# A change to a kernel

A Trainium2 kernel in raw Bass for eight cores. Each change is traced through the code before it is run; then its result is given, and at the end why.

## The inputs

From the reference program:

~~~python
kernel_name = 'mk_seq_preln_d1_jaxref_1024_644334'
def setup_inputs(seed: int = 0):
    np.random.seed(seed)
    _w = jnp.asarray
    def _L0_attn_setup():
        import jax, jax.numpy as jnp
        import numpy as np
        B, S, D = (4, 4096, 1024)
        key = jax.random.key(seed)
        ks = jax.random.split(key, 7)
        scale = 1.0 / np.sqrt(D)
        return {'x': jax.random.normal(ks[0], (B, S, D), dtype=jnp.float32), 'Wk': jax.random.normal(ks[1], (D, D), dtype=jnp.float32) * scale, 'bk': jax.random.normal(ks[2], (D,), dtype=jnp.float32) * scale, 'Wv': jax.random.normal(ks[3], (D, D), dtype=jnp.float32) * scale, 'bv': jax.random.normal(ks[4], (D,), dtype=jnp.float32) * scale, 'Wq': jax.random.normal(ks[5], (D, D), dtype=jnp.float32) * scale, 'bq': jax.random.normal(ks[6], (D,), dtype=jnp.float32) * scale}
    _L0_attn_in = _L0_attn_setup()
    def _L0_ffn_setup():
        import jax, jax.numpy as jnp
        import numpy as np
        MODEL_DIM = 1024
        HIDDEN = 2048
        NUM_GROUPS = 2
        EXPERTS_PER_GP = 4
        NUM_EXPERTS = NUM_GROUPS * EXPERTS_PER_GP
        TOP_K = 2
        B, T = (2, 2048)
        def _swiglu(x):
            a, b = jnp.split(x, 2, axis=-1)
            return jax.nn.silu(a) * b
        key = jax.random.key(seed)
        ks = jax.random.split(key, 7)
        s = 0.02
        return {'x': jax.random.normal(ks[0], (B, T, MODEL_DIM), jnp.float32), 'w_in': jax.random.normal(ks[1], (HIDDEN * 2, MODEL_DIM), jnp.float32) * s, 'w_out': jax.random.normal(ks[2], (MODEL_DIM, HIDDEN), jnp.float32) * s, 'w1': jax.random.normal(ks[3], (HIDDEN * 2, MODEL_DIM), jnp.float32) * s, 'w2': jax.random.normal(ks[4], (NUM_EXPERTS, MODEL_DIM, HIDDEN), jnp.float32) * s, 'wg': jax.random.normal(ks[5], (NUM_GROUPS, MODEL_DIM), jnp.float32) * s, 'we': jax.random.normal(ks[6], (NUM_EXPERTS, MODEL_DIM), jnp.float32) * s, 'gb': jnp.zeros((NUM_GROUPS,), jnp.float32), 'eb': jnp.zeros((NUM_EXPERTS,), jnp.float32)}
    _L0_ffn_in = _L0_ffn_setup()
    _d = {
        "L0_attn_x": _L0_attn_in["x"],
        "L0_attn_Wk": _L0_attn_in["Wk"],
        "L0_attn_bk": _L0_attn_in["bk"],
        "L0_attn_Wv": _L0_attn_in["Wv"],
        "L0_attn_bv": _L0_attn_in["bv"],
        "L0_attn_Wq": _L0_attn_in["Wq"],
        "L0_attn_bq": _L0_attn_in["bq"],
        "L0_ffn_w_in": _L0_ffn_in["w_in"],
        "L0_ffn_w_out": _L0_ffn_in["w_out"],
        "L0_ffn_w1": _L0_ffn_in["w1"],
        "L0_ffn_w2": _L0_ffn_in["w2"],
        "L0_ffn_wg": _L0_ffn_in["wg"],
        "L0_ffn_we": _L0_ffn_in["we"],
        "L0_ffn_gb": _L0_ffn_in["gb"],
        "L0_ffn_eb": _L0_ffn_in["eb"],
    }
    _x0 = _d["L0_attn_x"]
    _d["L0_attn_x"] = jax.random.normal(jax.random.fold_in(jax.random.key(seed), 1), (4, 8192, 1024), dtype=_x0.dtype)
    del _x0
    return _d
~~~

## The kernel

This version passes the check below. Parts that the changes do not touch are left out, as marked.

~~~python
import math
from collections import deque
from contextlib import ExitStack
import numpy as np
import ml_dtypes
import concourse.bass as bass
import concourse.mybir as mybir
from concourse.bass_utils import run_bass_kernel_spmd
F32 = mybir.dt.float32
BF16 = mybir.dt.bfloat16
I32 = mybir.dt.int32
ALU = mybir.AluOpType
ACTF = mybir.ActivationFunctionType
AX = mybir.AxisListType
BF = ml_dtypes.bfloat16
D = 1024
# ... lines 17 to 21 left out
C0 = 1.0 / 32.0
CLASSES = ((0, 1), (0, 2), (0, 3), (1, 3), (1, 2), (2, 3),
           (4, 5), (4, 6), (4, 7), (5, 7), (5, 6), (6, 7))
def _chunkmaj(a, p=128):
    R, C = a.shape
    return np.ascontiguousarray(
        a.reshape(R // p, p, C).transpose(1, 0, 2).reshape(p, (R // p) * C)
# ... lines 29 to 44 stand in the diff
    c = 1.0 / (N * math.sqrt(D))
    g[0, :] = c
    g[1:512, :] = math.sqrt(2.0) * np.cos(angn[1:512, :]) * c
    g[512, :] = alt[0:512] * c
    g[513:1024, :] = -math.sqrt(2.0) * np.sin(angn[1:512, :]) * c
    return {
        "ft": _chunkmaj(ft.astype(np.float32).astype(BF)),
        "gmat": _chunkmaj(g.astype(np.float32).astype(BF)),
        "ident": np.eye(128, dtype=np.float32),
        "ltri": np.triu(np.ones((128, 128), dtype=np.float32)),
# ... lines 55 to 58 left out
def build_nc(T=4096, TP=4096):
    assert T == 4096 and TP == 4096
    NT = T // 128
    NPT = TP // 128
    nc = bass.Bass("TRN2", target_bir_lowering=False)
    x_d = nc.dram_tensor("x", [T, D], F32, kind="ExternalInput")
    xp_d = nc.dram_tensor("xp", [TP, D], F32, kind="ExternalInput")
    mask_d = nc.dram_tensor("mask", [128, 1], F32, kind="ExternalInput")
    wk_d = nc.dram_tensor("Wk", [128, 8 * D], F32, kind="ExternalInput")
    wv_d = nc.dram_tensor("Wv", [128, 8 * D], F32, kind="ExternalInput")
    wq_d = nc.dram_tensor("Wq", [128, 8 * D], F32, kind="ExternalInput")
# ... lines 70 to 76 stand in the diff
    wia_d = nc.dram_tensor("w_inT_a", [16, 128, D], F32, kind="ExternalInput")
    wib_d = nc.dram_tensor("w_inT_b", [16, 128, D], F32, kind="ExternalInput")
    w1a_d = nc.dram_tensor("w1T_a", [16, 128, D], F32, kind="ExternalInput")
    w1b_d = nc.dram_tensor("w1T_b", [16, 128, D], F32, kind="ExternalInput")
    wo_d = nc.dram_tensor("w_outT", [128, 16 * D], F32, kind="ExternalInput")
    w2_d = nc.dram_tensor("w2T", [NE, 128, 16 * D], F32, kind="ExternalInput")
    wg_d = nc.dram_tensor("wgT", [128, 80], F32, kind="ExternalInput")
    gb_d = nc.dram_tensor("gbeb", [128, 10], F32, kind="ExternalInput")
    out_d = nc.dram_tensor("out", [T, D], F32, kind="ExternalOutput")
    x1s_d = nc.dram_tensor("x1s", [T, D], F32)
    hi_d = nc.dram_tensor("hi_s", [T, D], BF16)
    hs_d = nc.dram_tensor("hs_s", [NT, 128, 16, 128], BF16)
    y0_d = nc.dram_tensor("y0_s", [T, D], F32)
    rec_d = nc.dram_tensor("rec_s", [T, 16], F32)
    PE, DVE, ACT, SP, PL = nc.tensor, nc.vector, nc.scalar, nc.sync, nc.gpsimd
    with ExitStack() as glob:
        sem = lambda name: glob.enter_context(nc.semaphore(name))
        def at(name, kb, shape, dt):
            return nc.alloc_sbuf_tensor_at(name, shape, dt, offset=SB0 + int(kb * 1024))
        cofs = [204 * 1024]
        def cst(name, shape, dt):
            n = shape[1] * (2 if dt == BF16 else 4)
            o = cofs[0]
            cofs[0] += (n + 31) // 32 * 32
            assert SB0 + cofs[0] <= 229368
            return nc.alloc_sbuf_tensor_at(name, shape, dt, offset=SB0 + o)
        id_b = cst("id_b", [128, 128], BF16)
        lt_b = cst("lt_b", [128, 128], BF16)
        one_b = cst("one_b", [128, 128], BF16)
# ... lines 106 to 113 stand in the diff
        wg_b = cst("wg_b", [128, 80], BF16)
        gbb = cst("gbb", [128, 10], F32)
        stats = cst("stats", [128, 12], F32)
        aggr = cst("aggr", [128, 4], F32)
        rcol = cst("rcol", [128, 4], F32)
        nrm = cst("nrm", [128, 4], F32)
        qsc = cst("qsc", [128, 4], F32)
        st2 = cst("st2", [128, 12], F32)
        ag2 = cst("ag2", [128, 4], F32)
        rc2 = cst("rc2", [128, 4], F32)
        fl = cst("fl", [128, 8], I32)
        code = cst("code", [128, 4 * NT], I32)
        pos_i = cst("pos_i", [128, NT], I32)
        tok_i = cst("tok_i", [128, NT], I32)
        P = [glob.enter_context(nc.psum_tensor(f"P{i}", [128, D], F32)) for i in range(4)]
        hiT = at("hiT", 0, [128, 8 * T], BF16)
        hiT3 = hiT.ap().rearrange("p (dc n) -> p dc n", dc=8)
        s_cst = sem("s_cst")
        s_ini = sem("s_ini")
        CST = 128
        DVE.memset(one_b[:, :], 1.0)
        DVE.memset(eps_c[:, :], 1e-5)
        DVE.memset(negc[:, :], -C0)
        DVE.drain()
        DVE.engine_nop().then_inc(s_ini, 1)
        ACT.wait_ge(s_ini, 1)
# ... lines 140 to 146 stand in the diff
        sv_mt = sem("sv_mt")
        st_o = sem("st_o")
        sc_cc = sem("sc_cc")
        sx = [sem(f"sx{i}") for i in range(6)]
        cnt_sp = {0: 0, 1: 0, 2: 0, 3: 0}
        ld_need = {}
        ss = [sem(f"ss{i}") for i in range(2)]
        st_f = sem("st_f")
        sc_f = sem("sc_f")
# ... lines 156 to 158 left out
        sv_ln = sem("sv_ln")
# ... lines 160 to 169 left out
        st_m = sem("st_m")
        sc_m = sem("sc_m")
# ... lines 172 to 186 left out
        with ExitStack() as stA:
            wtk_b = at("wtk_b", 64, [128, 8 * D], BF16)
            wtv_b = at("wtv_b", 80, [128, 8 * D], BF16)
            wtq_b = at("wtq_b", 96, [128, 8 * D], BF16)
            ps_tr, ps_kv, ps_q, ps_id = P
            psA16 = ps_tr[:, 0:512].bitcast(BF16)
            psB16 = ps_tr[:, 512:1024].bitcast(BF16)
            xf = at("xf", 144, [128, 4 * D], F32)
            xln_b = at("xln_b", 160, [128, 2 * D], BF16)
# ... lines 196 to 275 stand in the diff
                PL.dma_start(wg_b[:, :], wg_d[:, :]).then_inc(s_cst, 16)
# ... lines 277 to 284 stand in the diff
                GTOT = NPT + NT
                def xsrc(g):
                    return xf[:, (g % 4) * D:(g % 4 + 1) * D]
                def sp_load(g):
                    if g >= 4:
                        SP.wait_ge(sv_td, g - 3)
                    ap = xp_t[g] if g < NPT else x_t[g - NPT]
# ... lines 292 to 295 left out
                def d_stats(g):
# ... lines 297 to 299 left out
                    DVE.drain()
                    DVE.bn_aggr(aggr[:, 2 * (g % 2):2 * (g % 2) + 2], stats[:, :])
                    DVE.drain()
                    DVE.engine_nop().then_inc(sv_st, 1)
                def a_lnexp(g):
                    r = g % 2
                    ACT.wait_ge(sv_st, g + 1)
                    if g >= 2:
                        ACT.wait_ge(sv_ln, g - 1)
                    ACT.activation(rcol[:, 2 * r + 1:2 * r + 2], aggr[:, 2 * r + 1:2 * r + 2],
                                   ACTF.Ln, bias=eps_c[:, 0:1])
                    ACT.drain()
                    ACT.activation(rcol[:, 2 * r:2 * r + 1], rcol[:, 2 * r + 1:2 * r + 2],
                                   ACTF.Exp, scale=-0.5)
                    ACT.drain()
                    ACT.activation(m2c[:, r:r + 1], aggr[:, 2 * r:2 * r + 1], ACTF.Identity,
                                   scale=rcol[:, 2 * r:2 * r + 1], bias=negc[:, 0:1])
                    ACT.drain()
                    ACT.nop().then_inc(sc_ln, 1)
                def d_apply(g):
                    r = g % 2
                    DVE.wait_ge(sc_ln, g + 1)
                    if g < NPT:
                        dst = xln_all[:, g * D:(g + 1) * D]
                    else:
                        t = g - NPT
                        if t >= 2:
                            DVE.wait_ge(st_xT, t - 1)
                        dst = xln_b[:, r * D:(r + 1) * D]
                    DVE.tensor_scalar(dst, xsrc(g), rcol[:, 2 * r:2 * r + 1], m2c[:, r:r + 1],
                                      ALU.mult, ALU.subtract)
                    DVE.drain()
                    DVE.engine_nop().then_inc(sv_ln, 1)
                    if g < NPT:
                        DVE.engine_nop().then_inc(sv_td, 1)
                def ln_chain(g):
# ... lines 336 to 361 stand in the diff
                    mi.then_inc(st_mt, 1)
                    DVE.wait_ge(st_mt, r + 1)
                    DVE.tensor_copy(
                        m_sb.ap().rearrange("p (q n) -> p q n", q=8)[:, r + 1:8, r * 128:(r + 1) * 128],
                        b[:, 0:(7 - r) * 128].rearrange("p (q n) -> p q n", n=128)).then_inc(sv_mt, 1)
                def p_trX(t):
                    PE.wait_ge(sv_ln, NPT + t + 1)
# ... lines 369 to 373 left out
                    for cc in range(8):
                        mi = PE.matmul(ps_kv[:, cc * 128:(cc + 1) * 128],
                                       xl[:, cc * 128:(cc + 1) * 128], id_b[:, :],
                                       start=True, stop=True)
                    mi.then_inc(st_xT, 1)
                def a_evacX(t):
# ... lines 380 to 382 left out
                    ACT.copy(xT_b[:, (t % 2) * D:(t % 2 + 1) * D], ps_kv[:, :]).then_inc(sc_xT, 1)
                def _pj(ps, xt, wt, dc, h):
                    return PE.matmul(ps[:, 512 * h:512 * (h + 1)],
# ... lines 386 to 388 left out
                def p_projK(t):
                    PE.wait_ge(sc_xT, t + 1)
                    xt = xT_b[:, (t % 2) * D:(t % 2 + 1) * D]
                    for dc in range(8):
                        for h in range(2):
                            mi = _pj(ps_kv, xt, wtk_b, dc, h)
                    mi.then_inc(st_k, 1)
                def p_projQ(t, h):
# ... lines 397 to 399 left out
                    for dc in range(8):
                        mi = _pj(ps_q, xt, wtq_b, dc, h)
                    if h == 1:
                        mi.then_inc(st_q, 1)
                def a_evacK(t):
# ... lines 405 to 407 left out
                    ACT.copy(kvs_b[:, 0:D], ps_kv[:, :]).then_inc(sc_k, 1)
                def p_projV(t):
                    if t == 0:
                        PE.wait_ge(sv_cr, 1)
                    elif t == 1:
                        PE.wait_ge(sc_v, 2)
                    elif t >= 2:
                        PE.wait_ge(sv_x1, t - 1)
                    xt = xT_b[:, (t % 2) * D:(t % 2 + 1) * D]
                    for h in range(2):
                        for dc in range(8):
                            mi = _pj(ps_id, xt, wtv_b, dc, h)
                        mi.then_inc(st_v, 1)
                def a_evacV(t):
                    for h in range(2):
# ... lines 423 to 429 stand in the diff
                    DVE.tensor_mul(t4, pa[:, 512:1024], pb[:, 0:512])
                    if half is not None:
                        DVE.wait_ge(*half)
# ... lines 433 to 442 stand in the diff
                    if t >= 2:
                        DVE.wait_ge(st_cm, t - 1)
                    cmul(kv_b[:, (t % 2) * D:(t % 2 + 1) * D],
                         kvs_b[:, 0:D], kvs_b[:, D:2 * D], (sc_v, 2 * t + 2))
                    DVE.engine_nop().then_inc(sv_kv, 1)
                def p_cum(t):
                    PE.wait_ge(sv_kv, t + 1)
# ... lines 450 to 457 left out
                    for h in range(2):
                        PE.matmul(ps_tr[:, 512 * h:512 * (h + 1)], e127[:, :],
                                  cqs_b[:, 512 * h:512 * (h + 1)], start=True, stop=False)
                        mi = PE.matmul(ps_tr[:, 512 * h:512 * (h + 1)], lt_b[:, :],
                                       kv[:, 512 * h:512 * (h + 1)], start=False, stop=True)
                    mi.then_inc(st_cm, 1)
                def a_evacCQ(t):
                    ACT.wait_ge(st_cm, t + 1)
                    ACT.wait_ge(st_q, t + 1)
                    if t >= 1:
                        ACT.wait_ge(sv_q1, t)
                    ACT.copy(cqs_b[:, 0:D], ps_tr[:, :]).then_inc(sc_cc, 1)
                    ACT.copy(cq2_b[:, :], ps_q[:, :]).then_inc(sc_cq, 1)
                def d_queried(t):
                    DVE.wait_ge(sc_cc, t + 1)
                    DVE.wait_ge(sc_cq, t + 1)
# ... lines 474 to 480 stand in the diff
                    if t >= 1:
                        ACT.wait_ge(sv_sc, t)
                    ACT.activation(sq_f[:, :], qd_b[:, :], ACTF.Square, accum_out=nrm[:, 0:1])
                    ACT.drain()
                    ACT.activation(nrm[:, 1:2], nrm[:, 0:1], ACTF.Ln)
                    ACT.drain()
                    ACT.activation(nrm[:, 2:3], nrm[:, 1:2], ACTF.Exp, scale=0.5)
                    ACT.drain()
                    ACT.nop().then_inc(sc_nm, 1)
                def d_qsc(t):
                    r = 2 * (t % 2)
                    DVE.wait_ge(sc_nm, t + 1)
                    DVE.tensor_scalar(nrm[:, 3:4], nrm[:, 2:3], 1e-9, None, ALU.add)
                    DVE.drain()
                    DVE.reciprocal(qsc[:, r:r + 1], nrm[:, 3:4])
                    DVE.drain()
                    DVE.tensor_scalar(qsc[:, r + 1:r + 2], qsc[:, r:r + 1], -1.0, None, ALU.mult)
                    DVE.drain()
                    DVE.engine_nop().then_inc(sv_sc, 1)
                def p_trQ(t):
                    PE.wait_ge(sv_q1, t + 1)
                    PE.wait_ge(sc_cq, t + 1)
                    for cc in range(8):
                        mi = PE.transpose(psA16[:, cc * 128:(cc + 1) * 128],
                                          qd_b[:, cc * 128:(cc + 1) * 128], id_b[:, :])
                    mi.then_inc(st_qT, 1)
                def a_evacQn(t):
# ... lines 508 to 510 left out
                    ACT.copy(qT_b[:, :], psA16).then_inc(sc_qT, 1)
                def p_idft(t):
# ... lines 513 to 519 left out
                    for h in range(2):
                        for i, fc in enumerate((0, 1, 4, 5)):
                            fc += 2 * h
                            mi = PE.matmul(ps_id[:, 512 * h:512 * (h + 1)],
# ... lines 524 to 526 left out
                    mi.then_inc(st_id, 1)
                def d_x1(t):
                    g = NPT + t
# ... lines 530 to 535 left out
                    ev = ps_id[:, 0:512].rearrange("p (o n) -> p o n", o=1).broadcast_to((128, 2, 512))
                    od = ps_id[:, 512:1024]
                    DVE.scalar_tensor_tensor(x1.rearrange("p (o n) -> p o n", o=2), ev,
                                             qsc[:, r:r + 1],
                                             xsrc(g).rearrange("p (o n) -> p o n", o=2),
                                             ALU.mult, ALU.add)
                    DVE.drain()
                    DVE.scalar_tensor_tensor(x1[:, 0:512], od, qsc[:, r:r + 1], x1[:, 0:512],
                                             ALU.mult, ALU.add)
                    DVE.scalar_tensor_tensor(x1[:, 512:1024], od, qsc[:, r + 1:r + 2],
                                             x1[:, 512:1024], ALU.mult, ALU.add)
                    DVE.drain()
# ... lines 548 to 552 left out
                a_lnexp(0)
                d_stats(1)
                ntile = [0]
                def ln_step():
                    pt = ntile[0]
                    ntile[0] += 1
                    sp_load(pt + 3)
                    d_apply(pt)
# ... lines 561 to 621 stand in the diff
                    if dc >= 2:
                        PE.wait_ge(sv_m, dc - 1)
                    for c8 in range(8):
                        for h in range(2):
                            mi = PE.matmul(psG[:, 512 * h:512 * (h + 1)],
                                           m_sb[:, c8 * D + dc * 128: c8 * D + (dc + 1) * 128],
                                           wtv_b[:, c8 * D + 512 * h: c8 * D + 512 * (h + 1)],
                                           start=(c8 == 0), stop=(c8 == 7))
                    mi.then_inc(st_o, 1)
# ... lines 631 to 636 left out
                    DVE.drain()
                    DVE.engine_nop().then_inc(sv_m, 1)
                def osum(dc):
                    PE.wait_ge(sv_m, dc + 1)
                    q = (dc % 2) * 2048
                    for j in range(4):
                        mi = PE.matmul(acc_ps[j], one_b[:, :], hh[:, q + j * 512:q + (j + 1) * 512],
                                       start=(dc == 0), stop=(dc == 7))
                    mi.then_inc(st_o, 1)
                diag(0)
                for dc in range(8):
                    if dc < 7:
                        diag(dc + 1)
                    osum(dc)
# ... lines 651 to 661 stand in the diff
                DVE.engine_nop().then_inc(sv_cr, 1)
            gm_b = at("gm_b", 112, [128, 8 * 512], BF16)
            PL.wait_ge(sc_f, 24)
            PL.dma_start(gm_b[:, :], gm_d[:, :]).then_inc(s_gm, 16)
            qd_b = at("qd_b", 128, [128, D], BF16)
            qT_b = at("qT_b", 132, [128, D], BF16)
            prod = at("prod", 134, [128, 4 * 512], BF16)
            kv_b = at("kv_b", 138, [128, 2 * D], BF16)
            kvs_b = at("kvs_b", 174, [128, 2 * D], BF16)
            x1_sb = at("x1_sb", 182, [128, 2 * D], F32)
            sq_f = at("sq_f", 168, [128, D], F32)
            hi_b = [at("hi0_b", 172, [128, D], BF16), at("hi1_b", 180, [128, D], BF16)]
            cq2_b = at("cq2_b", 178, [128, D], BF16)
            hi_t = hi_d.ap().rearrange("(n p) d -> n p d", p=128)
            def d_st2(t):
# ... lines 677 to 680 left out
                DVE.drain()
                DVE.bn_aggr(ag2[:, 2 * r:2 * r + 2], st2[:, :])
                DVE.drain()
                DVE.engine_nop().then_inc(sv_l2, 1)
            def a_ln2(t):
# ... lines 686 to 689 left out
                ACT.activation(rc2[:, 2 * r + 1:2 * r + 2], ag2[:, 2 * r + 1:2 * r + 2],
                               ACTF.Ln, bias=eps_c[:, 0:1])
                ACT.drain()
                ACT.activation(rc2[:, 2 * r:2 * r + 1], rc2[:, 2 * r + 1:2 * r + 2],
                               ACTF.Exp, scale=-0.5)
                ACT.drain()
                ACT.nop().then_inc(sc_l2, 1)
            def d_hi(t):
# ... lines 698 to 702 left out
                DVE.tensor_scalar(hi_b[r][:, :], x1_sb[:, r * D:(r + 1) * D],
                                  ag2[:, 2 * r:2 * r + 1], rc2[:, 2 * r:2 * r + 1],
                                  ALU.subtract, ALU.mult)
                DVE.drain()
                DVE.engine_nop().then_inc(sv_hi, 1)
            def p_trH(t, bank=psB16):
# ... lines 709 to 711 left out
                for cc in range(8):
                    mi = PE.transpose(bank[:, cc * 128:(cc + 1) * 128],
                                      hi_b[r][:, cc * 128:(cc + 1) * 128],
                                      id_b[:, :])
                mi.then_inc(st_hT, 1)
            def a_evacH(t, bank=psB16):
                ACT.wait_ge(st_hT, t + 1)
                ACT.copy(hiT3[:, :, t * 128:(t + 1) * 128],
                         bank.rearrange("p (dc n) -> p dc n", dc=8)).then_inc(sc_hT, 1)
# ... lines 721 to 733 left out
            for t in range(NT):
                g = NPT + t
# ... lines 736 to 816 left out
        gT = at("gT", 64, [128, 16 * 2048], BF16)
        wo_b = at("wo_b", 128, [128, 16 * D], BF16)
        x1r = at("x1r", 160, [128, 4 * D], F32)
        gat = at("gat", 176, [128, 3 * D], BF16)
        recs = at("recs", 182, [128, NT * 16], F32)
        wir = at("wir", 184, [128, 4 * 2 * D], BF16)
        WS = (4 * D, 6 * D, 0, 2 * D)
        sil = at("sil", 200, [128, 4 * 512], BF16)
        hst = [at(f"hst{i}", 64 + 16 * i, [128, NT * 256], BF16) for i in range(2)]
        wR = at("wR", 0, [128, 160 * 512], BF16)
        hsr = at("hsr", 64, [128, 4 * 2048], BF16)
        acc = at("acc", 160, [128, 4 * D], F32)
# ... lines 829 to 837 left out
        def bc(ap, k):
            return ap.broadcast_to((128, NT, k))
# ... lines 840 to 874 left out
        def dv(f, hand=False):
            def run():
                i = f()
                DVE.drain()
# ... lines 879 to 884 left out
        def build_routing():
            TT, TS, STT = DVE.tensor_tensor, DVE.tensor_scalar, DVE.scalar_tensor_tensor
            RX = AX.X
            def iota(pat, base, mult, n, dst):
                k = len(iotas)
                src = rtile(f"ii{k}", n, I32)
                iotas.append((pat, base, mult, n, src[:, :]))
                dv(lambda: DVE.tensor_copy(dst, src[:, :]))
# ... lines 893 to 902 left out
            def first():
                DVE.wait_ge(st_rt, 1)
                return TT(gl, P[2][:, 0:320].rearrange("p (t k) -> p t k", k=10),
                          gbb.ap().rearrange("p (o k) -> p o k", o=1).broadcast_to((128, NT, 10)),
                          ALU.add)
# ... lines 908 to 910 left out
            dv(lambda: TT(b3(gd, 2), gl[:, :, 0:2], bc(gmx, 2), ALU.subtract))
            dv(lambda: TS(pen[:, :, 0:1], sel1, -BIG, None, ALU.mult))
            dv(lambda: TS(pen[:, :, 1:2], sel1, 1.0, BIG, ALU.subtract, ALU.mult))
# ... lines 914 to 920 left out
            def exps():
# ... lines 922 to 924 left out
                ACT.drain()
                ACT.nop().then_inc(sc_rt, 1)
# ... lines 927 to 1006 left out
        def w_load(gi):
            s = gi % 4
            if gi >= 4:
                PL.wait_ge(st_s1, s1_end(gi - 4))
            hc = gi % 16
            pa, pb = (wia_d, wib_d) if gi < 32 else (w1a_d, w1b_d)
            PL.dma_start(wir[:, WS[s]: WS[s] + D], pa.ap()[hc]).then_inc(s_wi[s], 16)
            PL.dma_start(wir[:, WS[s] + D: WS[s] + 2 * D], pb.ap()[hc]).then_inc(s_wi[s], 16)
        def ab_step(gi, k, rhs, dst, first):
            s = gi % 4
            pa = P[0][:, (k % 2) * 512:(k % 2 + 1) * 512]
            pb = P[1][:, (k % 2) * 512:(k % 2 + 1) * 512]
# ... lines 1019 to 1025 left out
            for dc in range(8):
                mi = PE.matmul(pb, wir[:, WS[s] + D + dc * 128: WS[s] + D + (dc + 1) * 128],
                               rhs(dc), start=(dc == 0), stop=(dc == 7))
            mi.then_inc(st_s1, 1)
            sl = sil[:, (k % 4) * 512:(k % 4 + 1) * 512]
            ACT.wait_ge(st_s1, k + 1)
            ACT.activation(sl, pa, ACTF.Silu).then_inc(sc_sil, 1)
            DVE.wait_ge(sc_sil, k + 1)
            dst(sl, pb).then_inc(sv_g1, 1)
        def gates():
            PE.wait_ge(s_cst, CST)
            for t in range(NT):
                for dc in range(8):
                    mi = PE.matmul(P[2][:, 10 * t:10 * t + 10],
# ... lines 1040 to 1042 left out
            mi.then_inc(st_rt, 1)
# ... lines 1044 to 1050 left out
        def y_tile(m):
            ps = P[2 + m % 2]
# ... lines 1053 to 1061 left out
            for hc in range(16):
                for h in range(2):
                    mi = PE.matmul(ps[:, 512 * h:512 * (h + 1)],
# ... lines 1065 to 1067 left out
            mi.then_inc(st_y, 1)
# ... lines 1069 to 1082 left out
        def sorted_tr(t):
# ... lines 1084 to 1090 left out
            for cc in range(8):
                mi = PE.transpose(b[:, cc * 128:(cc + 1) * 128],
                                  gat[:, s * D + cc * 128: s * D + (cc + 1) * 128], id_b[:, :])
            mi.then_inc(st_sT, 1)
# ... lines 1095 to 1102 left out
        for pat, base, mult, n, dst in iotas:
            PL.iota(dst, pat, base=base, channel_multiplier=mult).then_inc(sp_io, 1)
# ... lines 1105 to 1219 left out
        for eng in (PE, DVE, PL):
            eng.wait_ge(sv_rt, RFIN)
# ... lines 1222 to 1234 left out
        def pe_visit(t, e):
# ... lines 1236 to 1239 left out
            PE.nop().then_inc(s_emp[j], -1)
            for hc in range(16):
                for h in range(2):
                    mi = PE.matmul(P[j][:, 512 * h:512 * (h + 1)],
# ... lines 1244 to 1246 left out
            mi.then_inc(s_ful[j], 1)
        def dve_visit(t, e):
# ... lines 1249 to 1255 left out
            DVE.drain()
# ... lines 1257 to 1297 left out
def kernel(L0_attn_x, L0_attn_Wk, L0_attn_bk, L0_attn_Wv, L0_attn_bv,
           L0_attn_Wq, L0_attn_bq, L0_ffn_w_in, L0_ffn_w_out, L0_ffn_w1,
           L0_ffn_w2, L0_ffn_wg, L0_ffn_we, L0_ffn_gb, L0_ffn_eb):
    Bsz, S, _ = L0_attn_x.shape
# ... lines 1302 to 1305 left out
        return np.ascontiguousarray(np.asarray(v, dtype=np.float32).reshape(8, 128).T)
# ... lines 1307 to 1333 left out
    for c in range(NCORES):
        bidx, half = c // 2, c % 2
# ... lines 1336 to 1343 left out
    for c in range(NCORES):
        bidx, half = c // 2, c % 2
# ... lines 1346 to 1348 left out
~~~

## The check

Each version is built for the chip and then run in the instruction-level simulator with its race detector on. The run must end, and the outputs must be finite and agree with the reference within bounds. A version can fail by a data race, a semaphore race, a deadlock, NaN or inf, wrong values, a read of memory that it has not written, or a refusal by the build. The simulator fills memory that was never written with NaN and refuses most reads of bytes that still belong to an earlier tile.

## Change 1, to the kernel above

~~~diff
--- before.py
+++ after.py
@@ -29,16 +29,18 @@
     )
 def _make_consts():
     N = D
-    j = np.arange(N, dtype=np.float64)
+    j = np.arange(512, dtype=np.float64)
     f = np.concatenate([np.arange(0, 512, 2), np.arange(1, 512, 2)]).astype(np.float64)
     ang = 2.0 * np.pi * np.outer(j, f) / N
     cosm = np.cos(ang)
     sinm = np.sin(ang)
     alt = np.where(np.arange(N) % 2 == 0, 1.0, -1.0)
-    ft = np.zeros((N, N), dtype=np.float64)
-    ft[:, 0:512] = cosm
-    ft[:, 512] = alt
-    ft[:, 513:1024] = -sinm[:, 1:512]
+    ft = np.zeros((512, N), dtype=np.float64)
+    ft[:, 0:256] = cosm[:, 0:256]
+    ft[:, 256:512] = -sinm[:, 0:256]
+    ft[:, 256] = alt[0:512]
+    ft[:, 512:768] = cosm[:, 256:512]
+    ft[:, 768:1024] = -sinm[:, 256:512]
     n_ = np.arange(512, dtype=np.float64)
     angn = 2.0 * np.pi * np.outer(f, n_) / N
     g = np.zeros((N, 512), dtype=np.float64)
@@ -70,7 +72,7 @@
     bk_d = nc.dram_tensor("bk", [128, 8], F32, kind="ExternalInput")
     bv_d = nc.dram_tensor("bv", [128, 8], F32, kind="ExternalInput")
     bq_d = nc.dram_tensor("bq", [128, 8], F32, kind="ExternalInput")
-    ft_d = nc.dram_tensor("ft", [128, 8 * D], BF16, kind="ExternalInput")
+    ft_d = nc.dram_tensor("ft", [128, 4 * D], BF16, kind="ExternalInput")
     gm_d = nc.dram_tensor("gmat", [128, 8 * 512], BF16, kind="ExternalInput")
     id_d = nc.dram_tensor("ident", [128, 128], F32, kind="ExternalInput")
     lt_d = nc.dram_tensor("ltri", [128, 128], F32, kind="ExternalInput")
@@ -106,8 +108,9 @@
         e127 = cst("e127", [128, 128], BF16)
         mask_f = cst("mask_f", [128, 1], F32)
         bcol = cst("bcol", [128, 24], F32)
+        bsd = cst("bsd", [128, 24], F32)
         wsum = cst("wsum", [128, 24], F32)
-        wadd = cst("wadd", [128, 24], F32)
+        vsd = cst("vsd", [128, 24], F32)
         m2c = cst("m2c", [128, 2], F32)
         negc = cst("negc", [128, 1], F32)
         eps_c = cst("eps_c", [128, 1], F32)
@@ -140,7 +143,8 @@
         PE.wait_ge(s_ini, 1)
         s_ft = sem("s_ft")
         s_gm = sem("s_gm")
-        s_w = [sem(f"s_w{i}") for i in range(4)]
+        s_w = [sem(f"s_w{i}") for i in range(3)]
+        sv_ge = sem("sv_ge")
         sc_w = sem("sc_w")
         sv_w = sem("sv_w")
         st_mt = sem("st_mt")
@@ -196,80 +200,84 @@
             xT_b = at("xT_b", 164, [128, 2 * D], BF16)
             cqs_b = at("cqs_b", 142, [128, D], BF16)
             with ExitStack() as stF:
-                ftb = at("ftb", 112, [128, 8 * D], BF16)
-                wch = at("wch", 128, [128, 4 * D], F32)
+                ftb = at("ftb", 112, [128, 4 * D], BF16)
+                wch = at("wch", 120, [128, 6 * D], F32)
                 wc_b = [at(f"wc{i}_b", 160 + 16 * i, [128, 8 * D], BF16) for i in range(2)]
                 m_sb = at("m_sb", 176, [128, 8 * D], BF16)
                 hh = at("hh", 168, [128, 2 * 4 * 512], BF16)
-                junk = at("junk", 192, [128, D], BF16)
+                junk = at("junk", 192, [128, 2 * D], BF16)
+                zero_b = at("zero_b", 200, [128, 512], BF16)
+                DVE.memset(zero_b[:, :], 0.0)
                 imp = at("imp", 192, [128, D], F32)
                 car = at("car", 196, [128, D], F32)
                 xln_all = at("xln_all", 0, [128, NPT * D], BF16)
                 w_ds = (wk_d, wv_d, wq_d)
                 wts = (wtk_b, wtv_b, wtq_b)
-                def w_load(j):
-                    if j >= 4:
-                        PL.wait_ge(sv_w, j - 3)
-                    PL.dma_start(wch[:, (j % 4) * D:(j % 4 + 1) * D],
-                                 w_ds[j // 8].ap()[:, (j % 8) * D:(j % 8 + 1) * D]
-                                 ).then_inc(s_w[j % 4], 16)
-                def w_sum(j):
-                    src = wch[:, (j % 4) * D:(j % 4 + 1) * D]
-                    ACT.wait_ge(s_w[j % 4], 16 * (j // 4 + 1))
-                    if j == 0:
-                        ACT.wait_ge(s_cst, CST)
-                        ACT.activation(bcol[:, :], bcol[:, :], ACTF.Identity, scale=1.0 / (D * C0))
-                    ACT.activation(junk[:, :], src, ACTF.Identity, accum_out=wsum[:, j:j + 1])
+                def wsrc(p, k):
+                    return wch[:, (p % 3 * 2 + k) * D:(p % 3 * 2 + k + 1) * D]
+                def w_load(p):
+                    if p >= 3:
+                        PL.wait_ge(sv_w, p - 2)
+                    w, jp = divmod(p, 4)
+                    for k in range(2):
+                        c = jp + 4 * k
+                        PL.dma_start(wsrc(p, k), w_ds[w].ap()[:, c * D:(c + 1) * D]
+                                     ).then_inc(s_w[p % 3], 16)
+                def w_sum(p):
+                    ACT.wait_ge(s_w[p % 3], 32 * (p // 3 + 1))
+                    for k in range(2):
+                        ai = ACT.activation(junk[:, k * D:(k + 1) * D], wsrc(p, k), ACTF.Identity, scale=-1.0 / D,
+                                            accum_out=wsum[:, 2 * p + k:2 * p + k + 1])
                     ACT.drain()
-                    ACT.activation(wadd[:, j:j + 1], wsum[:, j:j + 1], ACTF.Identity,
-                                   scale=-1.0 / D, bias=bcol[:, j:j + 1]).then_inc(sc_w, 1)
-                def w_add(j):
-                    src = wch[:, (j % 4) * D:(j % 4 + 1) * D]
-                    DVE.wait_ge(sc_w, j + 1)
-                    if j >= 16:
-                        DVE.wait_ge(st_f, 8 * (j // 8 - 1))
-                    DVE.tensor_scalar(wc_b[j // 8 % 2][:, (j % 8) * D:(j % 8 + 1) * D], src,
-                                      wadd[:, j:j + 1], None, ALU.add).then_inc(sv_w, 1)
-                def fold(g):
+                    ACT.nop().then_inc(sc_w, 1)
+                def w_add(p):
+                    w, jp = divmod(p, 4)
+                    DVE.wait_ge(sc_w, p + 1)
+                    if w >= 2:
+                        DVE.wait_ge(st_f, 8 * (w - 1))
+                    if p == 0:
+                        DVE.wait_ge(s_cst, CST)
+                        b4 = bcol.ap().rearrange("p (w k j) -> p w k j", w=3, k=2)
+                        DVE.tensor_scalar(bcol[:, :], bcol[:, :], 1.0 / (D * C0), None, ALU.mult)
+                        DVE.drain()
+                        d4 = bsd.ap().rearrange("p (k w j) -> p w k j", w=3, k=2)
+                        DVE.tensor_add(d4[:, :, 0, :], b4[:, :, 0, :], b4[:, :, 1, :])
+                        DVE.tensor_sub(d4[:, :, 1, :], b4[:, :, 0, :], b4[:, :, 1, :])
+                        DVE.drain()
+                    ops = (ALU.add, ALU.subtract)
+                    for k in range(2):
+                        DVE.scalar_tensor_tensor(
+                            vsd[:, 2 * p + k:2 * p + k + 1], wsum[:, 2 * p:2 * p + 1],
+                            wsum[:, 2 * p + 1:2 * p + 2], bsd[:, 12 * k + p:12 * k + p + 1],
+                            ops[k], ALU.add)
+                    DVE.drain()
+                    for k in range(2):
+                        di = DVE.scalar_tensor_tensor(
+                            wc_b[w % 2][:, (2 * jp + k) * D:(2 * jp + k + 1) * D], wsrc(p, 0),
+                            vsd[:, 2 * p + k:2 * p + k + 1], wsrc(p, 1), ALU.add, ops[k])
+                    di.then_inc(sv_w, 1)
+                def fold(g, ps):
                     w, dc = divmod(g, 8)
-                    ps = P[2 + g % 2]
                     if dc == 0:
-                        PE.wait_ge(sv_w, 8 * (w + 1))
-                    if g == 0:
-                        PE.wait_ge(s_ft, 32)
-                    if g >= 2:
-                        PE.wait_ge(sc_f, g - 1)
-                    for jc in range(8):
-                        for h in range(2):
+                        PE.wait_ge(sv_w, 4 * (w + 1))
+                    for h in range(2):
+                        for jp in range(4):
+                            o = (2 * jp + h) * D + dc * 128
                             mi = PE.matmul(
-                                ps[:, 512 * h:512 * (h + 1)],
-                                wc_b[w % 2][:, jc * D + dc * 128: jc * D + (dc + 1) * 128],
-                                ftb[:, jc * D + 512 * h: jc * D + 512 * (h + 1)],
-                                start=(jc == 0), stop=(jc == 7))
+                                ps[:, 512 * h:512 * (h + 1)], wc_b[w % 2][:, o:o + 128],
+                                ftb[:, jp * D + 512 * h: jp * D + 512 * (h + 1)],
+                                start=(jp == 0), stop=(jp == 3))
                     mi.then_inc(st_f, 1)
-                def fold_evac(g):
+                def fold_evac(g, ps):
                     w, dc = divmod(g, 8)
-                    ps = P[2 + g % 2]
                     ACT.wait_ge(st_f, g + 1)
-                    dst = wts[w][:, dc * D:(dc + 1) * D]
-                    if w == 0:
-                        d2 = dst.rearrange("p (a f) -> p a f", a=2)
-                        s2 = ps.ap().rearrange("p (a f) -> p a f", a=2)
-                        ACT.activation(d2[:, :, 1:512], s2[:, :, 1:512], ACTF.Identity,
-                                       scale=math.sqrt(2.0))
-                        ACT.activation(d2[:, :, 0:1], s2[:, :, 0:1], ACTF.Identity)
-                    elif w == 1:
-                        ACT.copy(dst, ps[:, :])
-                    else:
-                        ACT.activation(dst[:, 0:513], ps[:, 0:513], ACTF.Identity)
-                        ACT.activation(dst[:, 513:1024], ps[:, 513:1024], ACTF.Identity, scale=-1.0)
-                    ACT.drain()
-                    ACT.nop().then_inc(sc_f, 1)
-                for j in range(4):
-                    w_load(j)
-                for h in range(2):
-                    ACT.dma_start(ftb[:, 4 * h * D:4 * (h + 1) * D],
-                                  ft_d.ap()[:, 4 * h * D:4 * (h + 1) * D]).then_inc(s_ft, 16)
+                    dst = wts[w][:, dc * D:(dc + 1) * D].rearrange("p (r e k) -> p e r k", r=2, e=2)
+                    src = ps.ap().rearrange("p (e r k) -> p e r k", r=2, e=2)
+                    ACT.activation(dst, src, ACTF.Identity,
+                                   scale=math.sqrt(2.0) if w == 0 else 1.0).then_inc(sc_f, 1)
+                for p in range(3):
+                    w_load(p)
+                ACT.dma_start(ftb[:, :], ft_d[:, :]).then_inc(s_ft, 16)
                 PL.dma_start(id_b[:, :], id_d[:, :]).then_inc(s_cst, 16)
                 PL.dma_start(lt_b[:, :], lt_d[:, :]).then_inc(s_cst, 16)
                 PL.dma_start(mask_f[:, :], mask_d[:, :]).then_inc(s_cst, 16)
@@ -277,8 +285,8 @@
                 PL.dma_start(gbb[:, :], gb_d[:, :]).then_inc(s_cst, 16)
                 for i, b_d in enumerate((bk_d, bv_d, bq_d)):
                     PL.dma_start(bcol[:, 8 * i:8 * i + 8], b_d[:, :]).then_inc(s_cst, 16)
-                for j in range(4, 24):
-                    w_load(j)
+                for p in range(3, 12):
+                    w_load(p)
                 x_t = x_d.ap().rearrange("(n p) d -> n p d", p=128)
                 xp_t = xp_d.ap().rearrange("(n p) d -> n p d", p=128)
                 x1s_t = x1s_d.ap().rearrange("(n p) d -> n p d", p=128)
@@ -336,26 +344,30 @@
                     d_stats(g)
                     a_lnexp(g)
                     d_apply(g)
-                def gram(pt, r, ps):
-                    lo = r * 128
-                    for h in range(2):
-                        a = max(lo, 512 * h)
-                        if a >= 512 * (h + 1):
-                            continue
-                        o = 0 if r < 4 else 512
-                        mi = PE.matmul(ps[:, a - o:512 * (h + 1) - o],
-                                       xln_all[:, pt * D + lo:pt * D + lo + 128],
-                                       xln_all[:, pt * D + a:pt * D + 512 * (h + 1)],
-                                       start=(pt == 0), stop=(pt == NPT - 1))
+                BANK = [P[i // 2][:, (i % 2) * 512:(i % 2 + 1) * 512] for i in range(8)]
+                STREAM = ((0, 0, 512, 0, 0), (0, 512, 1024, 1, 0), (1, 128, 640, 2, 0),
+                          (1, 640, 1024, 3, 0), (2, 256, 768, 4, 0), (2, 768, 1024, 5, 0),
+                          (3, 384, 896, 6, 0), (3, 896, 1024, 3, 384), (4, 512, 1024, 7, 0),
+                          (6, 768, 1024, 5, 256))
+                REST = ((5, 640, 1024, 7, 0), (7, 896, 1024, 7, 384))
+                def gram(pt, parts):
+                    if pt == 0:
+                        for k in {p_[3] for p_ in parts if p_[4] > 0}:
+                            PE.matmul(BANK[k], id_b[:, :], zero_b[:, :], start=True, stop=False)
+                    for r, a, b, k, o in parts:
+                        two = any(p_[3] == k and p_[4] > 0 for p_ in parts)
+                        mi = PE.matmul(BANK[k][:, o:o + b - a],
+                                       xln_all[:, pt * D + r * 128:pt * D + r * 128 + 128],
+                                       xln_all[:, pt * D + a:pt * D + b],
+                                       start=(pt == 0 and not two),
+                                       stop=(pt == NPT - 1 and (o > 0 or not two)))
                     return mi
-                def gram_evac(r, ps):
-                    ACT.wait_ge(st_m, r + 1)
-                    o = 0 if r < 4 else 512
-                    ACT.copy(m_sb[:, r * D + r * 128:(r + 1) * D], ps[:, r * 128 - o:1024 - o]
-                             ).then_inc(sc_m, 1)
-                def gram_tr(r, bank):
-                    b = bank.bitcast(BF16)
-                    PE.wait_ge(sc_m, r + 1)
+                def gram_evac(eng, part):
+                    r, a, b, k, o = part
+                    f = ACT.copy if eng is ACT else DVE.tensor_copy
+                    return f(m_sb[:, r * D + a:r * D + b], BANK[k][:, o:o + b - a])
+                def gram_tr(r, k):
+                    b = BANK[k].bitcast(BF16)
                     for q in range(r + 1, 8):
                         mi = PE.transpose(b[:, (q - r - 1) * 128:(q - r) * 128],
                                           m_sb[:, r * D + q * 128:r * D + (q + 1) * 128], id_b[:, :])
@@ -423,7 +435,7 @@
                         ACT.wait_ge(st_v, 2 * t + h + 1)
                         ACT.copy(kvs_b[:, D + 512 * h:D + 512 * (h + 1)],
                                  ps_id[:, 512 * h:512 * (h + 1)]).then_inc(sc_v, 1)
-                def cmul(dst_ap, pa, pb, half=None):
+                def cmul(dst_ap, pa, pb, half=None, conj=False):
                     t1, t2 = prod[:, 0:512], prod[:, 512:1024]
                     t3, t4 = prod[:, 1024:1536], prod[:, 1536:2048]
                     DVE.tensor_mul(t1, pa[:, 0:512], pb[:, 0:512])
@@ -433,10 +445,16 @@
                     DVE.tensor_mul(t2, pa[:, 512:1024], pb[:, 512:1024])
                     DVE.tensor_mul(t3, pa[:, 0:512], pb[:, 512:1024])
                     DVE.drain()
-                    DVE.tensor_sub(dst_ap[:, 1:512], t1[:, 1:512], t2[:, 1:512])
-                    DVE.tensor_add(dst_ap[:, 513:1024], t3[:, 1:512], t4[:, 1:512])
-                    DVE.tensor_copy(dst_ap.rearrange("p (a n) -> p a n", a=2)[:, :, 0],
-                                    prod[:, 0:1024].rearrange("p (a n) -> p a n", a=2)[:, :, 0])
+                    d2 = dst_ap.rearrange("p (a n) -> p a n", a=2)[:, :, 0]
+                    r2 = prod[:, 0:1024].rearrange("p (a n) -> p a n", a=2)[:, :, 0]
+                    if conj:
+                        DVE.tensor_add(dst_ap[:, 1:512], t1[:, 1:512], t2[:, 1:512])
+                        DVE.tensor_sub(dst_ap[:, 513:1024], t4[:, 1:512], t3[:, 1:512])
+                        DVE.tensor_copy(d2, r2)
+                    else:
+                        DVE.tensor_sub(dst_ap[:, 1:512], t1[:, 1:512], t2[:, 1:512])
+                        DVE.tensor_add(dst_ap[:, 513:1024], t3[:, 1:512], t4[:, 1:512])
+                        DVE.tensor_scalar(d2, r2, math.sqrt(0.5), None, ALU.mult)
                     DVE.drain()
                 def d_products(t):
                     DVE.wait_ge(sc_v, 2 * t + 1)
@@ -474,7 +492,7 @@
                     if t >= 1:
                         DVE.wait_ge(sc_nm, t)
                         DVE.wait_ge(st_qT, t)
-                    cmul(qd_b[:, :], cqs_b[:, 0:D], cq2_b[:, :])
+                    cmul(qd_b[:, :], cqs_b[:, 0:D], cq2_b[:, :], conj=True)
                     DVE.engine_nop().then_inc(sv_q1, 1)
                 def a_norm(t):
                     ACT.wait_ge(sv_q1, t + 1)
@@ -561,61 +579,73 @@
                     d_stats(pt + 2)
                     a_lnexp(pt + 1)
                 PE.wait_ge(s_cst, CST)
+                PE.wait_ge(s_ft, 16)
+                for p in range(8):
+                    if p >= 4:
+                        fold_evac(2 * (p - 4), P[2 * (p - 4) % 4])
+                        fold_evac(2 * (p - 4) + 1, P[(2 * (p - 4) + 1) % 4])
+                    w_sum(p)
+                    ln_step()
+                    w_add(p)
+                    if p == 3:
+                        for g in range(8):
+                            if g >= 4:
+                                PE.wait_ge(sc_f, g - 3)
+                            fold(g, P[g % 4])
+                for g in range(8, 16):
+                    PE.wait_ge(sc_f, g - 3)
+                    fold(g, P[g % 4])
+                DVE.tensor_copy(e127[:, :], id_b[:, 127:128].broadcast_to((128, 128)))
+                qp = 8
+                while ntile[0] < NPT:
+                    if ntile[0] < 12:
+                        i = 2 * (ntile[0] - 8)
+                        fold_evac(8 + i, P[i % 4])
+                        fold_evac(9 + i, P[(i + 1) % 4])
+                    q = qp < 12 and ntile[0] >= 13 + 5 * (qp - 8)
+                    if q:
+                        w_sum(qp)
+                    ln_step()
+                    if q:
+                        w_add(qp)
+                        qp += 1
+                PE.wait_ge(sc_f, 16)
+                for pt in range(NPT):
+                    PE.wait_ge(sv_ln, pt + 1)
+                    mi = gram(pt, STREAM)
+                mi.then_inc(st_m, 1)
+                ACT.wait_ge(st_m, 1)
+                DVE.wait_ge(st_m, 1)
+                for i in (8, 0, 1, 6):
+                    gram_evac(ACT, STREAM[i]).then_inc(sc_m, 1)
+                for i in (2, 3, 7, 4, 5, 9):
+                    gram_evac(DVE, STREAM[i]).then_inc(sv_ge, 1)
+                a_lnexp(NPT + 1)
+                PE.wait_ge(sc_m, 1)
+                for pt in range(NPT):
+                    mi = gram(pt, REST)
+                mi.then_inc(st_m, 1)
+                ACT.wait_ge(st_m, 2)
+                for part in REST:
+                    gram_evac(ACT, part).then_inc(sc_m, 1)
+                PE.wait_ge(sc_m, 4)
+                PE.wait_ge(sv_ge, 6)
+                for r in range(4):
+                    gram_tr(r, r)
+                PE.wait_ge(sc_m, 6)
                 for i in range(8):
-                    w_sum(i)
-                    if i in (3, 5, 7):
-                        ln_step()
-                    w_add(i)
-                DVE.wait_ge(s_cst, CST)
-                DVE.tensor_copy(e127[:, :], id_b[:, 127:128].broadcast_to((128, 128)))
-                pt = 0
-                for g in range(24):
-                    ready = ntile[0]
-                    if g >= 1:
-                        fold_evac(g - 1)
-                    if g + 8 < 24:
-                        w_sum(g + 8)
-                    while ntile[0] < min(NPT, 3 + (g + 1) * 29 // 23):
-                        ln_step()
-                    if g + 8 < 24:
-                        w_add(g + 8)
-                    fold(g)
-                    while pt < ready:
-                        PE.wait_ge(sv_ln, pt + 1)
-                        m0 = gram(pt, 0, P[0])
-                        m1 = gram(pt, 1, P[1])
-                        pt += 1
-                fold_evac(23)
-                a_lnexp(NPT + 1)
-                m0.then_inc(st_m, 1)
-                m1.then_inc(st_m, 1)
+                    if i >= 2:
+                        PE.wait_ge(sc_f, 16 + i - 1)
+                    fold(16 + i, P[2 + i % 2])
+                    fold_evac(16 + i, P[2 + i % 2])
+                for r in range(4, 7):
+                    PE.wait_ge(sv_mt, r - 3)
+                    gram_tr(r, r - 4)
                 DVE.wait_ge(st_f, 24)
                 d_apply(NPT)
                 d_apply(NPT + 1)
-                gram_evac(0, P[0])
-                gram_evac(1, P[1])
+                acc_ps = (P[0][:, 0:512], P[0][:, 512:1024], P[3][:, 0:512], P[3][:, 512:1024])
                 PE.wait_ge(sc_f, 24)
-                def gram_row(r, ps):
-                    for pt in range(NPT):
-                        mi = gram(pt, r, ps)
-                    mi.then_inc(st_m, 1)
-                    gram_evac(r, ps)
-                gram_row(2, P[2])
-                gram_row(3, P[3])
-                gram_tr(0, P[0][:, 0:512])
-                gram_tr(1, P[0][:, 512:1024])
-                gram_row(4, P[1][:, 0:512])
-                gram_row(5, P[1][:, 512:1024])
-                gram_tr(2, P[2][:, 0:512])
-                gram_tr(3, P[3][:, 0:512])
-                gram_row(6, P[2][:, 512:1024])
-                gram_row(7, P[3][:, 512:1024])
-                PE.wait_ge(sv_mt, 2)
-                gram_tr(4, P[0][:, 0:512])
-                gram_tr(5, P[0][:, 512:1024])
-                gram_tr(6, P[1][:, 0:512])
-                acc_ps = (P[0][:, 0:512], P[0][:, 512:1024], P[3][:, 0:512], P[3][:, 512:1024])
-                PE.wait_ge(sc_m, 8)
                 PE.wait_ge(sv_mt, 7)
                 def diag(dc):
                     psG = P[1 + dc % 2]
@@ -651,11 +681,11 @@
                 ACT.wait_ge(st_o, 16)
                 ACT.copy(imp[:, 0:512], acc_ps[1])
                 ACT.copy(imp[:, 512:1024], acc_ps[3]).then_inc(sc_w, 1)
-                DVE.wait_ge(sc_w, 25)
+                DVE.wait_ge(sc_w, 13)
                 DVE.tensor_sub(car[:, 1:512], acc_ps[0][:, 1:512], imp[:, 1:512])
-                DVE.tensor_copy(car[:, 0:1], acc_ps[0][:, 0:1])
+                DVE.tensor_scalar(car[:, 0:1], acc_ps[0][:, 0:1], math.sqrt(0.5), None, ALU.mult)
                 DVE.tensor_add(car[:, 513:1024], acc_ps[2][:, 1:512], imp[:, 513:1024])
-                DVE.tensor_copy(car[:, 512:513], imp[:, 0:1])
+                DVE.tensor_scalar(car[:, 512:513], imp[:, 0:1], math.sqrt(0.5), None, ALU.mult)
                 DVE.drain()
                 DVE.tensor_scalar(cqs_b[:, 0:D], car[:, :], mask_f[:, 0:1], None, ALU.mult)
                 DVE.drain()
~~~

### Trace

1. Hunks in order.
- Constants: `ft` becomes 512 rows, columns even cos, even sin, odd cos, odd sin; `ft_d` [128, 4*D].
- `cst`: `bsd`, `vsd` added, `wadd` gone; `s_w` has 3 entries, `sv_ge` is new.
- Buffers: `ftb` 112-120 KiB, `wch` 120-144, `junk` 192-196, `zero_b` 200-201 with a DVE memset.
- `w_load/w_sum/w_add` work on chunk pairs; `fold` has 4 K-steps; `fold_evac` permutes columns.
- `gram`, `gram_evac`, `gram_tr` are rebuilt on `BANK`, `STREAM`, `REST`.
- `cmul` gains `conj` and sqrt(0.5).
- New schedule; `sc_w` wait 13; `car` scaling.

2. Space. `ftb` is 8192 B, `wch` 24576 B, ending at 144 KiB where `xf` starts. `bsd` adds 96 B; the `cst` total cannot be formed, since `SB0` is left out. `zero_b` lies above `car` (196-200), in a range nothing else in this phase uses.

3. Weight ring. `w_load(3)` waits `sv_w >= 1`, which is `w_add(0)`, slot 0. `w_sum(3)` waits `s_w[0] >= 64`: two loads of 2x16. `w_load(11)` waits `sv_w >= 9`, which is `w_add(8)`, slot 2. The eight constant DMAs are queued on PL before `w_load(3)`, so `DVE.wait_ge(s_cst, CST)` in `w_add(0)` can be met. `sc_w` counts 12 sums plus the `imp` copy: 13 matches.

4. `junk` on ACT. Within `w_sum` the two writes go to separate halves, and `ACT.drain()` precedes the next pair. `wsum` is read by DVE after `sc_w`, which is raised after that drain.

5. Indices in `w_add`. `d4 = "p (k w j) -> p w k j"` puts sums at 4w+j = p and differences at 12+p; the read is `12 * k + p`. `vsd` for k=0 is (ws0+ws1)+bsum, for k=1 (ws0-ws1)+bdiff, and `wc_b` gets (W0+v) op W1. The `[P,1]` tensor `wsum[:, 2p+1]` is a legal pointer scalar in the same quadrant. Drains separate `bcol`, `bsd` and `vsd` from their readers. Since cos at j+512 carries (-1)^f, sums feed even f (h=0) and differences odd f (h=1); `alt` has equal sign at j and j+512 and sits in the even block.

6. Column order. PSUM holds (e, r, k); the destination (r, e, k) gives real [even, odd], imaginary [even, odd], with `alt` at column 512. K is now scaled by sqrt 2 everywhere, and sqrt(0.5) on columns 0 and 512 in `cmul` and `car` removes it. Q is no longer negated: conj gives real t1+t2 and imaginary t4-t3 = ai·br - ar·bi, the conjugate product.

7. Folds. g=0..3 use P0..P3; g=4 waits `sc_f >= 1`, the evacuation of P0; g=15 waits 12, evacuation of fold 11 in P3. ACT evacuates 0..7 at p=4..7 and 8..15 at `ntile` 8..11 with `P[i % 4]`, equal to `P[(8+i) % 4]`. Q pairs run at `ntile` 13, 18, 23, 28; `w_add(8)` waits `st_f >= 8` before overwriting `wc_b[0]`. `ln_step` runs 32 times and `a_lnexp(NPT + 1)` follows. No wait points to a later instruction of the waiting engine.

8. `zero_b`: who orders its write before its first read? The memset carries no increment and is issued after the `s_ini` increment. PE reads it at pt=0 after `PE.wait_ge(sv_ln, 1)`; `d_apply(0)` issues `DVE.drain()` before raising `sv_ln`, and the memset is earlier on DVE. That drain covers it.

9. Accumulation flags. Banks 3 and 5 get one `start=True` zero matmul over all 512 columns, then only `start=False` parts, so both groups add onto zeros. In bank 3 the part at o=0 never has `stop`; the part at 384 has it last. The Trainium skill, "PSUM — Partial Sum Buffer", states that the last flag has no observable effect; how the check tracks it is not printed. Rows cover r*128..1024: r=1 128-640-1024, r=3 384-896-1024, r=5 and 7 in `REST`.

10. Evacuations. ACT reads banks 7, 0, 1, 6; DVE reads 2, 3, 3, 4, 5, 5; no bank is shared. `REST` writes bank 7 after `sc_m >= 1`, the copy of `STREAM[8]`. `m_sb` (176-192) overlaps `wc_b[1]`, last read by fold 15, before `st_m`. `gram_tr(0..3)` writes banks 0..3 after `sc_m >= 4` and `sv_ge >= 6`.

11. Q folds. `fold(16)` writes P2 (banks 4, 5), freed by `sv_ge >= 6`; `fold(17)` writes P3 (banks 6, 7) after `sc_m >= 6`; `sv_w >= 12` is waited at dc=0. `gram_tr(4..6)` reuse banks 0..2 after `sv_mt` 1..3. `d_apply(NPT)` writes `xln_b` over `wc_b[0]` after `st_f >= 24`.

12. Removed drain in `fold_evac`. The increment now sits on the single activation, a completion signal. Later ACT writes to reused bytes: `imp` over `junk` follows the drain in `w_sum(11)`. `gm_b` (112-120) waits `sc_f >= 24` and overlaps `ftb`.

13. Moved `DVE.wait_ge(s_cst, CST)`: it stands in `w_add(0)`, ahead of the `e127` copy on the same engine. ACT no longer reads `bcol`. DVE scales `bcol` in place after that wait.

14. Neighbours on DVE in `w_add`. The two `wc_b` writes are disjoint, and only the second increments `sv_w`. The passing code had one instruction per increment. The Trainium skill, "PSUM — Partial Sum Buffer", calls the VectorE queue strict FIFO; "VectorE: DVE Perf Modes" says the next op does not start until the pipe empties, but warns this is no visibility fence. The k=0 write is therefore covered only by queue order for jp=3; the unchanged `a_evacCQ`-style pair `imp` copies rely on the same order, and PL's overwrite of `wch` and PE's read both follow the later op's completion. A report here is possible, not certain.

15. `diag(0)` writes P1 (banks 2, 3) after `sv_mt >= 7`; `diag(1)` writes P2 after `sc_f >= 24`; `osum` writes P0 and P3 under the same waits. `hh` (168-176) overlaps `wc_b[0]`, read last by fold 23, before `st_o`.

16. Weighing. No fault certain on every schedule was found: counts 13, 16, 24, 4, 6, 7 agree with their increments, and the algebra matches. Open possibilities are the unstopped group in banks 3 and 5, the single increment in step 14, and bf16 rounding of sums. The riskiest new access is the `REST` zero matmul into bank 7, closed by `PE.wait_ge(sc_m, 1)`, with `zero_b` closed by `PE.wait_ge(sv_ln, pt + 1)`. The version is expected to pass.

Verdict before the run: it passes the check (chance of passing: 62 in 100).

### Result

The version passed the check. It also gave the right result on a Trainium2 chip.

## Why change 1 passed

A near version failed with a data race:

~~~text
PsumBankConflict: PSUM bank conflict (core 0): Activation READ(P1) and the earlier DVE READ(P1) both use PSUM bank 3, partitions 0-31, and nothing orders them: the earlier instruction is DVE instruction #291 and engine Activation is only synchronized with DVE instructions through #284.
Prior Instruction I-1579 : DVE TensorCopy out=[dt.bfloat16@m_sb_88_set+1664:[[8192, 128], [1, 384]]] in=[dt.float32@P1_set+512:[[1024, 128], [1, 384]]]  update:S[sv_ge]++1
Current Instruction I-1577 : ACT TensorCopy out=[dt.bfloat16@m_sb_88_set+3968:[[8192, 128], [1, 128]]] in=[dt.float32@P1_set+896:[[1024, 128], [1, 128]]]  update:S[sc_m]++1
~~~

From that version to this one:

~~~diff
--- before.py
+++ after.py
@@ -617,7 +617,7 @@
                 ACT.wait_ge(st_m, 1)
                 DVE.wait_ge(st_m, 1)
-                for i in (8, 0, 1, 6, 7):
+                for i in (8, 0, 1, 6):
                     gram_evac(ACT, STREAM[i]).then_inc(sc_m, 1)
-                for i in (2, 3, 4, 5, 9):
+                for i in (2, 3, 7, 4, 5, 9):
                     gram_evac(DVE, STREAM[i]).then_inc(sv_ge, 1)
                 a_lnexp(NPT + 1)
@@ -629,9 +629,9 @@
                 for part in REST:
                     gram_evac(ACT, part).then_inc(sc_m, 1)
-                PE.wait_ge(sc_m, 5)
-                PE.wait_ge(sv_ge, 5)
+                PE.wait_ge(sc_m, 4)
+                PE.wait_ge(sv_ge, 6)
                 for r in range(4):
                     gram_tr(r, r)
-                PE.wait_ge(sc_m, 7)
+                PE.wait_ge(sc_m, 6)
                 for i in range(8):
                     if i >= 2:
~~~

The tightest place is the evacuation of the packed Gram banks, where ACT and DVE both start on `st_m >= 1` and neither waits on the other's copies. Bank 3 (the upper half of `P1`) holds two parts: `STREAM[3]` = `(1, 640, 1024, 3, 0)` and `STREAM[7]` = `(3, 896, 1024, 3, 384)`.

The rule comes from the Trainium skill, "PSUM — Partial Sum Buffer": two engines on one bank and quadrant at once collide, even when both only read and their columns are disjoint. The message applies the same rule.

In the near version index 7 stood in ACT's list and index 3 in DVE's. The message names that pair. I-1579 on DVE reads 384 columns at `P1_set+512` into `m_sb` offset 1664 = 1024 + 640. I-1577 on ACT reads 128 columns at `P1_set+896` = 512 + 384 into offset 3968 = 3·1024 + 896.

The line `for i in (2, 3, 7, 4, 5, 9):` puts both bank-3 copies on DVE, as both bank-5 copies already were. ACT keeps banks 7, 0, 1, 6. The waits follow the new counts: `sc_m` 4, `sv_ge` 6, and `sc_m` 6 after the two `REST` copies.

The trace in hindsight. Step 10 decided it: ACT on banks 7, 0, 1, 6, DVE on 2, 3, 3, 4, 5, 5, none shared. Step 16 ranked the bank-7 zero matmul as riskiest instead of this split.

Step 9 holds: the part at o=0 never has `stop` in bank 3. The same is true in bank 5 and in `REST`'s bank 7, so step 16's "banks 3 and 5" omits bank 7. Step 14 is wrong to call the `imp` copies "`a_evacCQ`-style": each copy in `a_evacCQ` carries its own increment (`sc_cc`, `sc_cq`), while the `imp` pair shares one on `sc_w`.

The result settles step 9's doubt about the last flag, step 14's single `sv_w` increment, and bf16 rounding for these inputs. Step 2 rested on the left-out `SB0`; step 7's `a_lnexp(NPT + 1)` needs a `d_stats` call, which `ln_step` prints as `d_stats(pt + 2)`.

To carry over. When several accumulation groups are packed into one PSUM bank and the evacuation is split between ACT and DVE, map each copy to its bank. Every copy from one bank and quadrant must sit on one engine or be ordered by a semaphore, and the waits must be recounted.
